# A change to a kernel

A Trainium2 kernel in raw Bass. Each change is traced through the code before it is run; then its result is given, and at the end why.

## The inputs

The reference program's inputs, by name, type and shape:

~~~text
x: float32 [64, 32, 512]
condB_codebook: float32 [64]
itok_Bx16_0_63: int32 [64, 16]
itok_B_207_1644: int32 [64]
L0_cond_weight: float32 [512, 512]
L0_cond_scale_log: float32 [512, 4, 1]
L0_cond_lora_A: float32 [64, 512]
L0_cond_lora_B: float32 [512, 64]
L1_cond_Wq: float32 [4096, 512]
L1_cond_Wk: float32 [1024, 512]
L1_cond_Wv: float32 [1024, 512]
L1_cond_Wo: float32 [512, 4096]
L1_cond_q_norm_w: float32 [128]
L1_cond_k_norm_w: float32 [128]
L1_cond_k_cache: float32 [64, 32, 8, 128]
L1_cond_v_cache: float32 [64, 32, 8, 128]
~~~

## The kernel

This version passes the check below. Parts that the changes do not touch are left out, as marked.

~~~python
import concourse.bass as bass
from concourse import mybir
from concourse.alu_op_type import AluOpType as ALU
from contextlib import ExitStack
ACT = mybir.ActivationFunctionType
AX = mybir.AxisListType
F32 = mybir.dt.float32
F16 = mybir.dt.float16
BF16 = mybir.dt.bfloat16
I32 = mybir.dt.int32
U32 = mybir.dt.uint32
P = 128
B, S, HID = 64, 32, 512
D, HQ, HK = 128, 32, 8
REP = HQ // HK
PAGES, PSIZE, NPP = 64, 32, 16
L = NPP * PSIZE
NKEY = L + S
TILES = B * S // P
BPT = P // S
HALVES = 2
KVH = HK // HALVES
QHH = KVH * REP
IC = HID // P
CH = L // P
UPT = BPT * KVH
GROUPS = KVH + 2
# ... lines 28 to 30 left out
NORMED = [0, 1, 3, 4, 5]
QUERY_GROUPS = len(NORMED) - 1
PPC = P // PSIZE
# ... lines 34 to 37 left out
OWN = QHH
PIECES = (GROUPS + KVH) * 4
PIECE_SLOTS = list(range(1, OWN + 1)) + [UPT * t + sl for t in range(1, TILES) for sl in (1, 8, 13)][:PIECES]
NUM_CHUNK = 8
PASSES = [(c, a, b) for c in range(IC) for a, b in ((0, 0), (0, 1), (1, 0))]
NPASS = len(PASSES)
FIRST_PLAN = dict(
    proj={2 * k + 2 + i: (k, i) for k in range(GROUPS) for i in range(2)},
    squares={2 * k + 3: k for k in NORMED}, scale={2 * k + 4: k for k in NORMED},
    rope={2 * k + 4: k for k in NORMED}, add={2 * k + 5: k for k in NORMED},
    turn={2 * k + 5: k for k in NORMED}, turned={2 * k + 6: k for k in NORMED}, values=7)
TILE_PLAN = dict(
    proj={0: [(0, 0, 8)], 1: [(0, 8, 12), (1, 0, 4)], 2: [(1, 4, 12)], 3: [(2, 0, 8)], 4: [(2, 8, 12)],
          5: [(3, 0, 6)], 6: [(3, 6, 12)], 7: [(4, 0, 6)], 8: [(4, 6, 12)], 9: [(5, 0, 6)], 10: [(5, 6, 12)]},
# ... lines 52 to 58 stand in the diff
SCALE = 1.0 / D ** 0.5
NEG = -1e30
# ... lines 61 to 65 left out
def build(nc, x, codebook, block_table, seqlens, weight, scale_log, lora_A, lora_B,
# ... lines 67 to 77 left out
    wd_d = nc.dram_tensor("weights_split", (GROUPS + KVH, P, 4, 2 * HID), F16).ap()
# ... lines 79 to 82 left out
    with ctx:
# ... lines 84 to 100 left out
        kTn = sb("kTn", [P, 2, 2, KVH * P], F16)
# ... lines 102 to 110 left out
        wsrc = sb("wsrc", [P, 2, HID], F32)
        wdst = sb("wdst", [P, 2, HID], F16)
# ... lines 113 to 115 left out
        split = sb("split", [P, 2, HID], F16)
# ... lines 117 to 119 left out
        rows = sb("rows", [P, HALVES * NB4], U32)
        page_no = sb("page_no", [1, 2 * NUM_CHUNK * NPP], I32)
        ident = sb("ident", [P, P], F32)
# ... lines 123 to 132 left out
        WOp = pb("WOp", [P, 512], F32)
        TRp = pb("TRp", [P, 512], F32)
# ... lines 135 to 145 stand in the diff
            "proj_done", "sq_done", "var_done", "rstd_done", "scaled", "rope_part", "rope_done",
            "tr_done", "tr_hi", "tr_lo", "split_high", "split_low", "keys_turned", "vn_hi", "vn_lo", "y_done", "yin_loaded", "y_stored", "xT_loaded")}
        G = type("G", (), block_sems)
# ... lines 149 to 151 left out
        wsrc_loaded = [G.wsrc_loaded_0, G.wsrc_loaded_1]
# ... lines 153 to 207 left out
        negident = p5[:, 0, :]
# ... lines 209 to 213 left out
        vin = [pf[:, 2048:3072], pf[:, 3072:4096], v5[:, 0, :, :].rearrange("p b n -> p (b n)").bitcast(F32)]
        kst = [pages[:, c0:c0 + 1024].rearrange("p (q h l n) -> p q h l n", q=PPC, h=KVH, l=2) for c0 in (8192, 9216, 14336, 15360)]
        vst = [pages[:, 10240 + 2048 * r:10240 + 2048 * (r + 1)].rearrange("p (f l n) -> p f l n", f=HALVES, l=2) for r in range(2)]
# ... lines 217 to 241 left out
        NC = PAGES // PPC
        NI = NC * HALVES
        with nc.Block() as block:
            def bank_ready(phase, k):
                return (G.pair_sums, 3 * phase + k + 1) if k < 3 else (G.summed, NP * (phase + 1))
            @block.sync
            def _(sp):
# ... lines 249 to 255 stand in the diff
                sp.dma_start(cbc[:, 0:1], codebook[0:NCB - 1].rearrange("(n o) -> n o", o=1)).then_inc(G.codebook_loaded, 16)
                sp.dma_start(cbc[:, 1:2], codebook[1:NCB].rearrange("(n o) -> n o", o=1)).then_inc(G.codebook_loaded, 16)
                sp.dma_start(lB, lora_B.rearrange("(c p) r -> p c r", p=P)).then_inc(G.lora_loaded, 16)
                sp.dma_start(lA, lora_A).then_inc(G.lora_loaded, 16)
                sp.dma_start(slog.rearrange("p (c g) -> p c g", c=4), scale_log.rearrange("(c p) g o -> p c (g o)", p=P)).then_inc(G.loaded, 16)
                sp.dma_start(wgt.rearrange("p (c i) -> p c i", c=4), weight.rearrange("(c p) i -> p c i", p=P)).then_inc(G.weight_loaded, 16)
# ... lines 262 to 268 left out
                sp.dma_start(bt_raw, page_list.to_broadcast([P, B * NPP])).then_inc(G.pages_loaded, 16)
                load(1)
                sp.wait_ge(G.norm_done_first, 1)
                load(2)
                for c in range(NC):
                    for f in range(HALVES):
                        n = HALVES * c + f
# ... lines 276 to 282 stand in the diff
                        load(c + 3)
                sp.wait_ge(G.pages_bounded, 2)
# ... lines 285 to 290 left out
                for done in vst_stored:
                    sp.wait_ge(done, 16 * NC // 2)
# ... lines 293 to 301 left out
            def _(pe):
                def turn(n):
# ... lines 304 to 307 left out
                    for h in range(KVH):
                        m = nc.tensor.matmul(t_bank[n % 3][:, h * P:(h + 1) * P], kin[c % 3][:, (f * KVH + h) * D:(f * KVH + h + 1) * D], ident[:, :],
                                             start=(h == 0), stop=(h == KVH - 1), is_transpose=True)
                    m.then_inc(G.kt_turned, 1)
                def rest(n):
# ... lines 313 to 324 stand in the diff
                    m = nc.tensor.transpose(TRp[0:64, c * P:(c + 1) * P], lB[:, c, :], ident[:, :])
                m.then_inc(G.lora_turned, 1)
                pe.wait_ge(G.lora_copied, 1)
                for c in range(4):
                    if c >= 2:
                        pe.wait_ge(G.delta_done, c - 1)
                    nc.tensor.matmul(PR[:, c % 2, :], lBT[:, c * P:(c + 1) * P], lA, start=True, stop=True).then_inc(G.deltas, 1)
                pe.wait_ge(G.sq_done, 1)
                nc.tensor.matmul(TRp[:, 0:NCB], tiny[0:63, 8:9].to_broadcast([63, P]), ident[0:63, 0:NCB], start=True, stop=True).then_inc(G.jump_turned, 1)
                turn(0)
                turn(1)
                turn(2)
# ... lines 337 to 344 stand in the diff
                    pe.wait_ge(G.diag_done, 2 * (j + 1) if phase == 0 else 2 * NP)
                    for k in range(4):
                        if phase == 1 and j == 0:
                            pe.wait_ge(G.sums_out, k + 1)
                        m = nc.tensor.matmul(q_bank[k], pair_weights[j], mask16[step % RING][:, k * 512:(k + 1) * 512], start=(j == 0), stop=(j == NP - 1))
                        if j == NP - 1 and k < 3:
                            m.then_inc(G.pair_sums, 1)
                    m.then_inc(G.summed, 1)
# ... lines 353 to 361 stand in the diff
                    pe.wait_ge(G.sums_out, 4 + k + 1)
                    nc.tensor.matmul(q_bank[k], joined[0], sums[0][k], start=True, stop=False)
                    nc.tensor.matmul(q_bank[k], joined[1], sums[1][k], start=False, stop=True).then_inc(G.bank_joined, 1)
                for k in range(4):
                    pe.wait_ge(G.weff_done, k + 1)
# ... lines 367 to 374 left out
            def _(a):
                def keys_high(n):
# ... lines 377 to 379 left out
                    nc.scalar.activation(kst[n % 4][:, :, :, 0, :], t_bank[n % 3].rearrange("p (h q n) -> p q h n", h=KVH, q=PPC), ACT.Copy).then_inc(G.kt_hi, 1)
                def keys_low(n):
                    a.wait_ge(G.kt_rest, n + 1)
                    nc.scalar.activation(kst[n % 4][:, :, :, 1, :], t_bank[n % 3].rearrange("p (h q n) -> p q h n", h=KVH, q=PPC), ACT.Copy).then_inc(G.kt_lo, 1)
                def values_high(c):
                    a.wait_ge(vin_loaded[c % 3], 16 * (c // 3 + 1))
# ... lines 386 to 394 stand in the diff
                def sums_out(phase, k):
                    a.wait_ge(*bank_ready(phase, k))
                    nc.scalar.activation(sums[phase][k], q_bank[k], ACT.Copy).then_inc(G.sums_out, 1)
                a.wait_ge(G.lora_turned, 1)
                nc.scalar.activation(lBT, TRp[0:64, :], ACT.Copy).then_inc(G.lora_copied, 1)
                for c in range(4):
                    a.wait_ge(G.deltas, c + 1)
                    nc.scalar.activation(delta[:, c * HID:(c + 1) * HID], PR[:, c % 2, :], ACT.Copy, scale=LORA_SCALE).then_inc(G.delta_done, 1)
# ... lines 403 to 406 left out
                a.wait_ge(G.norm_done_first, 1)
                for phase in range(2):
                    rows_of = norm[64 * phase:64 * phase + 64, :]
                    for half in range(2):
# ... lines 411 to 418 stand in the diff
                    phase, j = divmod(step, NP)
                    if phase == 0 and j + AHEAD < NP:
                        weights_of_pair(j + AHEAD)
                    if phase == 1 and j == 0:
                        for k in range(4):
                            sums_out(0, k)
                    if step == 36:
# ... lines 426 to 428 left out
                        nc.scalar.activation(cs[:, :, 0, :], ak.rearrange("p (t f) -> p t f", t=TILES), ACT.Sin, bias=halfpi, scale=-1.0).then_inc(G.trig_done, 1)
                    if step in (47, 50, 56, 59):
                        place = (47, 50, 56, 59).index(step)
                        w, h8 = place // 2, place % 2
# ... lines 433 to 435 left out
                    if step % 2 == 0 and step // 2 + 2 < NI:
# ... lines 437 to 448 stand in the diff
                for k in range(4):
                    a.wait_ge(G.weff_turned, k + 1)
                    nc.scalar.activation(weT[:, :, 0, k * P:(k + 1) * P], t_bank[(NI + k) % 3].rearrange("p (c n) -> p c n", c=IC), ACT.Copy, scale=WS).then_inc(G.weff_hi, 1)
            @block.vector
            def _(v):
# ... lines 454 to 538 left out
                v.wait_ge(G.loaded, 16)
# ... lines 540 to 555 left out
                v.wait_ge(G.weight_loaded, 16)
                for c in range(4):
                    cols = slice(c * HID, (c + 1) * HID)
                    v.wait_ge(G.delta_done, c + 1)
                    V.tensor_tensor(norm[:, cols], wgt[:, cols], delta[:, cols], ALU.add).then_inc(G.norm_sum, 1)
                for c in range(4):
                    cols = slice(c * HID, (c + 1) * HID)
                    v.wait_ge(G.norm_sum, c + 1)
                    m = V.tensor_tensor(norm[:, cols].rearrange("p (g i) -> p g i", i=P), norm[:, cols].rearrange("p (g i) -> p g i", i=P),
                                        rscale_t[:, 4 * c:4 * c + 4].rearrange("p (g o) -> p g o", o=1).to_broadcast([P, 4, P]), ALU.mult)
                m.then_inc(G.norm_done_first, 1)
                v.wait_ge(G.jump_turned, 1)
                V.tensor_copy(jump2[0:64, :], TRp[0:64, 0:NCB:2])
# ... lines 569 to 574 stand in the diff
                    phase, j = divmod(step, NP)
                    if step >= RING:
                        v.wait_ge(G.summed, step - RING + 1)
                    if j == 0:
                        v.wait_ge(rows_paired[phase], 2 * 16)
# ... lines 580 to 585 stand in the diff
                        v.wait_ge(G.mask_table, 16)
                        V.tensor_copy(seq_colf, seq_col).then_inc(G.mask_table, 1)
# ... lines 588 to 590 left out
                def weff_low(k):
                    v.wait_ge(G.weff_hi, k + 1)
                    V.scalar_tensor_tensor(weT[:, :, 1, k * P:(k + 1) * P], t_bank[(NI + k) % 3].rearrange("p (c n) -> p c n", c=IC), WS,
                                           weT[:, :, 0, k * P:(k + 1) * P], ALU.mult, ALU.subtract).then_inc(G.weff_lo, 1)
                for k in range(4):
                    c0, c1 = k * 512, (k + 1) * 512
                    a_ = acc[:, c0:c1]
                    v.wait_ge(G.bank_joined, k + 1)
                    V.scalar_tensor_tensor(a_, q_bank[k], base, norm[:, c0:c1], ALU.add, ALU.subtract).then_inc(G.weff_chain, 1)
                    v.wait_ge(G.weff_chain, 3 * k + 1)
                    V.tensor_tensor(a_, a_, norm[:, c0:c1], ALU.add).then_inc(G.weff_chain, 1)
                    v.wait_ge(G.weff_chain, 3 * k + 2)
                    V.tensor_tensor(a_.rearrange("p (g i) -> p g i", i=P), a_.rearrange("p (g i) -> p g i", i=P),
                                    scale_t[:, 4 * k:4 * k + 4].rearrange("p (g o) -> p g o", o=1).to_broadcast([P, 4, P]), ALU.mult).then_inc(G.weff_chain, 1)
                    v.wait_ge(G.weff_chain, 3 * k + 3)
                    V.tensor_tensor(a_, a_, delta[:, c0:c1], ALU.add).then_inc(G.weff_done, 1)
# ... lines 607 to 671 left out
        def load_numbers(sp, chunk):
            first = 2 + chunk * NUM_CHUNK
            n = min(NUM_CHUNK, HALVES * B - first)
            place = chunk % 2 * NUM_CHUNK
            sp.dma_start(page_no[0:1, place * NPP:(place + n) * NPP], page_row[:, first * NPP:(first + n) * NPP]).then_inc(G.numbers_loaded, 16)
        def load_pages(sp, numbers, buf, which=range(NPP)):
# ... lines 678 to 686 left out
        def load_new_values(sp, tile):
            for place, part in enumerate((0, 1, 0)):
                sp.dma_start(v5[place * S:(place + 1) * S, tile % 2, :, :], vn_d[tile % 2, part].rearrange("(b p) n -> p b n", b=BPT)).then_inc(v5_loaded[tile % 2], 16)
        def load_xT(sp, tile):
            sp.dma_start(xT[:, :, :, :].rearrange("p c l n -> p (c l n)"), xT_d[tile % TILES]).then_inc(G.xT_loaded, 16)
        def load_table(sp, tile):
            sp.dma_start(rope_s[:, :], rope_d[tile % TILES]).then_inc(G.table_loaded, 16)
# ... lines 694 to 703 stand in the diff
            sp.dma_start(Wt[:, :].rearrange("p (c n) -> p c n", c=IC * 2)[:, :, GROUP_COL[k]:GROUP_COL[k] + HID], wd_d[k].rearrange("p c (l n) -> p (c l) n", l=2)).then_inc(wt_loaded[k], 16)
        def load_output_group(sp, g):
            sp.dma_start(WoT[:, 4 * g:4 * g + 4, :, :].rearrange("p c l n -> p (c l n)"), wd_d[GROUPS + g].rearrange("p c n -> p (c n)")).then_inc(wot_loaded[g], 16)
# ... lines 707 to 709 left out
        def first_block():
# ... lines 711 to 728 left out
            with nc.Block() as block:
# ... lines 730 to 859 left out
                def _(a):
# ... lines 861 to 884 left out
                    def scale_heads(k):
                        m_ = norm_no(k)
                        a.wait_ge(G.rstd_done, 2 * (m_ + 1))
                        for j in range(4):
                            m = nc.scalar.activation(qn[:, m_ % 2, j * D:(j + 1) * D], bank(k)[:, j * D:(j + 1) * D], ACT.Copy,
                                                     scale=rstd[m_ % 2][:, j:j + 1])
# ... lines 891 to 978 left out
                def _(g):
                    def root(k):
                        m_ = norm_no(k)
                        g.wait_ge(G.var_done, m_ + 1)
                        nc.gpsimd.tensor_scalar(rstd[m_ % 2], var[m_ % 2], 1.0 / D, EPS * WS * WS, ALU.mult, ALU.add).then_inc(G.rstd_done, 1)
# ... lines 984 to 1003 left out
        def tile_block(tts, proj, wo):
            NT = len(tts)
            NU = UPT * NT
            NB = BPT * NT
            FLUSH = 4
            plan = TILE_PLAN
# ... lines 1010 to 1019 stand in the diff
            def bank(k):
# ... lines 1021 to 1025 left out
            with nc.Block() as block:
                def rotated(tt, k, part):
                    nt = 1 - tt
# ... lines 1029 to 1032 left out
                def _(sp):
# ... lines 1034 to 1040 left out
                    load_numbers(sp, 1)
                    load_table(sp, 1)
# ... lines 1043 to 1049 stand in the diff
                        if batch < NB:
                            chunk, place = divmod(batch - 2, NUM_CHUNK)
                            if place == 0 and chunk >= 1:
                                sp.wait_ge(G.numbers_loaded, 16 * chunk)
                                if 2 + (chunk + 1) * NUM_CHUNK < NB:
                                    load_numbers(sp, chunk + 1)
                            numbers = page_numbers(chunk % 2 * NUM_CHUNK + place)
# ... lines 1057 to 1067 stand in the diff
                                load_piece(sp, own)
                                own += 1
# ... lines 1070 to 1072 left out
                            sp.wait_ge(G.qk_done, KVH * (past + 1))
                        if batch < NB:
                            for part in (range(0, 5), range(5, 10), range(10, NPP)):
                                load_pages(sp, numbers, batch % KBUFS, part)
                                if own < OWN + 2 and (past >= 0 or own < 4):
                                    sp.wait_ge(G.w_turned, own - 1)
                                    load_piece(sp, own)
# ... lines 1080 to 1085 stand in the diff
                            sp.wait_ge(G.vn_lo, ti + 1)
                            store_new_values(sp, ti + 1)
                        if b == 2 and ti + 1 < NT:
                            if ti >= 1:
                                sp.wait_ge(G.pv_done, UPT * ti)
# ... lines 1091 to 1098 left out
                        if ti == TILES - 2:
                            for k in ((0, 1), (2, 3), (4, 5), ())[b]:
                                sp.wait_ge(G.w_stored, 16 * 4 * (k + 1))
                                sp.wait_ge(G.proj_done, GROUPS * ti + k + 1)
                                load_group(sp, k)
                        if ti == TILES:
                            for g, parts in (((), (), ((0, 4),), ((1, 6), (2, 7), (3, 9)))[b]):
                                sp.wait_ge(G.w_stored, 16 * PIECES)
                                sp.wait_ge(G.wo_part, NWO * wo.index(ti) + parts)
                                load_output_group(sp, g)
                    for buf in range(KBUFS):
                        sp.wait_ge(k_loaded[buf], 16 * NPP * sum(n % KBUFS == buf for n in range(2, NB)))
# ... lines 1111 to 1115 left out
                def _(pe):
                    c5_out = Op[:, P:2 * P]
                    def scores(u):
                        tt, b, h, par = unit(u)
# ... lines 1120 to 1144 left out
                    def values(u):
                        tt, b, h, par = unit(u)
# ... lines 1147 to 1162 left out
                        nc.tensor.matmul(o, v5[:, tt, b, h * D:(h + 1) * D], p5[:, u % 2, :], start=False, stop=True).then_inc(G.pv_done, 1)
                    def project(ti, tt, k, m0, m1):
# ... lines 1165 to 1176 left out
                        for i in range(m0, m1):
                            c, xl, wl = PASSES[i]
                            m = nc.tensor.matmul(bank(k), xT[:, c, xl, :], Wp[:, c, wl, GROUP_COL[k]:GROUP_COL[k] + HID], start=(i == 0), stop=(i == NPASS - 1))
                        if m1 == NPASS:
                            m.then_inc(G.proj_done, 1)
                    def turn_rotated(ti, k, sl):
                        m_ = norm_no(ti, k)
# ... lines 1184 to 1204 stand in the diff
                        if first == 0 and n >= 1:
                            pe.wait_ge(G.y_done, n)
                        if ready or first == 0:
                            pe.wait_ge(G.o_lo, ready or UPT * ti)
                        if first == 0 and ti == 1:
                            pe.wait_ge(G.w_lo, OWN)
# ... lines 1211 to 1216 left out
                        m.then_inc(G.wo_part, 1)
                    for s, tt, sl in slots:
# ... lines 1219 to 1222 left out
                        if ti in proj:
                            for k, m0, m1 in plan["proj"].get(sl, ()):
                                project(ti, tt, k, m0, m1)
                        late = sl in plan["proj"]
                        if ti in wo and sl in plan["wo"] and not late:
                            output(ti, tt, *plan["wo"][sl])
# ... lines 1229 to 1231 left out
                            turn_new(s - 2)
                        if ti in wo and sl in plan["wo"] and late:
# ... lines 1234 to 1240 stand in the diff
                            turn_probs(s - 2)
                        if s > NU:
                            group = s - NU - 1
                            output(NT, tts[0], 4 * group, 4 * group + 4, NU - KVH + 1 + group)
# ... lines 1245 to 1247 left out
                    for group in (2, 3):
                        output(NT, tts[0], 4 * group, 4 * group + 4, NU - KVH + 1 + group)
                @block.scalar
                def _(a):
                    c5_out = Op[:, P:2 * P]
                    def new_probs(u):
# ... lines 1254 to 1256 left out
                        nc.scalar.activation(p5[:, u % 2, :], c5_out, ACT.Copy).then_inc(G.p5_done, 1)
                    def probs_high(u):
# ... lines 1259 to 1261 left out
                        nc.scalar.activation(pts[:, u % 2, 0, :], PTp[:, :], ACT.Copy).then_inc(G.pt_hi, 1)
                    def exps(u):
# ... lines 1264 to 1266 left out
                        nc.scalar.activation(masked[:, u % 3, :], masked[:, u % 3, :], ACT.Exp, bias=nmax[u % 2], scale=-1.0, accum_out=psum_row[u % 2]).then_inc(G.exp_done, 1)
                    def o_high(u):
                        tt, b, h, par = unit(u)
# ... lines 1270 to 1287 left out
                    def scale_heads(ti, k):
# ... lines 1289 to 1292 left out
                        for j in range(4):
                            m = nc.scalar.activation(qn[:, m_ % 2, j * D:(j + 1) * D], bank(k)[:, j * D:(j + 1) * D], ACT.Copy,
                                                     scale=rstd[m_ % 2][:, j:j + 1])
                        m.then_inc(G.scaled, 1)
                    def new_values(ti, tt):
# ... lines 1298 to 1300 left out
                        nc.scalar.activation(vn[:, 0, :], bank(2), ACT.Copy, scale=1.0 / WS).then_inc(G.vn_hi, 1)
                    def rotated_high(ti, tt, k):
                        if k == 0:
                            a.wait_ge(G.rope_done, norm_no(ti, k) + 1)
                            if ti >= 1:
                                a.wait_ge(G.keys_turned, 16 * ti)
                            nc.scalar.activation(split[:, 0, :], qr[:, norm_no(ti, k) % 2, :], ACT.Copy).then_inc(G.split_high, 1)
                            return
                        a.wait_ge(G.tr_done, turn_no(ti, k) + 1)
# ... lines 1310 to 1319 stand in the diff
                            o_high(s - 4)
                        if s >= 3:
                            new_probs(s - 3)
                        if ti in proj and sl in plan["turned"]:
                            rotated_high(ti, tt, plan["turned"][sl])
                        if s - 1 in piece_at:
                            piece_high(piece_at[s - 1])
# ... lines 1327 to 1329 left out
                        if ti in proj:
                            if sl in plan["scale"]:
                                scale_heads(ti, plan["scale"][sl])
                            if sl in plan["squares"]:
                                squares(ti, plan["squares"][sl])
                            if sl == plan["values"]:
                                new_values(ti, tt)
                            if sl == plan["keys"]:
                                a.wait_ge(G.split_low, ti + 1)
                                a.dma_start(kTn[:, 1 - tt, :, :].rearrange("p l (h n) -> p (l h) n", h=KVH), split[:, :, :].rearrange("p l n -> p (l n)"), transpose=True).then_inc(G.keys_turned, 16)
                    for s in range(NU, NU + FLUSH):
                        o_high(s - 4)
                        if s - 3 < NU:
                            new_probs(s - 3)
                        if s - 2 < NU:
                            probs_high(s - 2)
                @block.vector
                def _(v):
                    V = nc.vector
                    def maxima(u):
                        tt, b, h, par = unit(u)
# ... lines 1351 to 1361 left out
                    def probs_low(u):
                        v.wait_ge(G.pt_hi, u + 1)
                        V.tensor_tensor(pts[:, u % 2, 1, :], PTp[:, :], pts[:, u % 2, 0, :], ALU.subtract).then_inc(G.pt_lo, 1)
# ... lines 1365 to 1369 left out
                    def o_low(u):
                        tt, b, h, par = unit(u)
# ... lines 1372 to 1377 left out
                    def rotate(ti, tt, k):
# ... lines 1379 to 1383 left out
                        if m_ >= 2 and kb == 0:
                            v.wait_ge(G.split_low, before + 1)
# ... lines 1386 to 1398 left out
                    def rotated_low(ti, tt, k):
                        if k == 0:
                            v.wait_ge(G.split_high, ti + 1)
                            V.tensor_tensor(split[:, 1, :], qr[:, norm_no(ti, k) % 2, :], split[:, 0, :], ALU.subtract).then_inc(G.split_low, 1)
# ... lines 1403 to 1406 left out
                        V.tensor_tensor(dst, src, high, ALU.subtract).then_inc(G.tr_lo, 1)
                    def new_values_low(ti, tt):
                        v.wait_ge(G.vn_hi, ti + 1)
                        V.scalar_tensor_tensor(vn[:, 1, :], bank(2), 1.0 / WS, vn[:, 0, :], ALU.mult, ALU.subtract).then_inc(G.vn_lo, 1)
                    def residual(ti):
                        n = wo.index(ti)
                        v.wait_ge(G.wo_part, NWO * (n + 1) if ti < NT else NWO * n + QHH // 4)
                        v.wait_ge(G.yin_loaded, 16 * (n + 1))
# ... lines 1415 to 1421 stand in the diff
                            normalise(s - 1)
                        if s >= 4:
                            o_low(s - 4)
                        maxima(s)
                        if ti in proj:
                            if sl in plan["turned"]:
                                rotated_low(ti, tt, plan["turned"][sl])
                            if sl == plan["values_low"]:
# ... lines 1430 to 1448 left out
                def _(g):
                    def root(ti, k):
                        m_ = norm_no(ti, k)
                        g.wait_ge(G.var_done, m_ + 1)
                        nc.gpsimd.tensor_scalar(rstd[m_ % 2], var[m_ % 2], 1.0 / D, EPS * WS * WS, ALU.mult, ALU.add).then_inc(G.rstd_done, 1)
# ... lines 1454 to 1459 left out
                    def new_columns(u):
# ... lines 1461 to 1467 left out
                        nc.gpsimd.tensor_tensor(n5[:, u % 2, 2 * S:3 * S], new, n5[:, u % 2, 0:S], ALU.subtract).then_inc(G.n5_done, 1)
                    for s, tt, sl in slots:
                        ti = s // UPT
                        if ti in proj and sl in plan["root"]:
                            root(ti, plan["root"][sl])
                        if s >= 1:
                            new_columns(s - 1)
                        if ti in proj and sl in plan["add"]:
                            add_rotated(ti, plan["add"][sl])
                        m, place = divmod(s - 3, KVH)
# ... lines 1478 to 1484 stand in the diff
                        g.wait_ge(v_loaded[par], 16 * CH * sum(n % 2 == par for n in range(2, NB)))
# ... lines 1486 to 1488 left out
        tile_block([t % 2 for t in range(ALL_TILES)], proj=range(ALL_TILES - 1), wo=range(1, ALL_TILES + 1))
# ... lines 1490 to 1509 left out
~~~

## The check

Each version is built for the chip and then run in the instruction-level simulator with its race detector on. The run must end, and the outputs must be finite and agree with the reference within bounds. A version can fail by a data race, a semaphore race, a deadlock, NaN or inf, wrong values, a read of memory that it has not written, or a refusal by the build. The simulator fills memory that was never written with NaN and refuses most reads of bytes that still belong to an earlier tile.

## Change 1, to the kernel above

~~~diff
--- before.py
+++ after.py
@@ -52,7 +52,7 @@
     squares={1: 0, 3: 1, 6: 3, 8: 4, 10: 5}, values=5, values_low=6,
     root={2: 0, 4: 1, 7: 3, 9: 4, 11: 5}, scale={2: 0, 4: 1, 7: 3, 9: 4, 11: 5},
     rope={3: 0, 5: 1, 8: 3, 10: 4, 12: 5}, add={4: 0, 6: 1, 9: 3, 11: 4, 13: 5},
-    keys=14, turn={6: 1, 10: 3, 12: 4, 14: 5}, turned={6: 0, 7: 1, 11: 3, 13: 4, 15: 5},
+    keys=12, turn={6: 1, 10: 3, 12: 4, 14: 5}, turned={6: 0, 7: 1, 11: 3, 13: 4, 15: 5},
     wo={4: (0, 1), 7: (1, 2), 8: (2, 3), 9: (3, 4), 11: (4, 7), 12: (7, 9), 13: (9, 12), 14: (12, 14), 15: (14, 16)})
 WS = 64.0
 EPS = 1e-6
@@ -135,11 +135,11 @@
         PR = pb("PR", [P, 2, 512], F32)
         block_sems = {n: sem(n) for n in (
             "loaded", "codebook_loaded", "tables_loaded", "positions", "angles", "abs_done", "trig_done", "table_part", "table_done", "bank_summed", "weff_turned", "weff_hi", "weff_lo", "const_done", "chain_v", "chain_g", "chain_a", "pe_done", "evac_hi", "evac_lo", "jump_turned", "x_first", "stage_first", "stage_loaded_0", "stage_loaded_1",
-            "table_loaded", "wsrc_loaded_0", "wsrc_loaded_1", "w_turned", "w_hi", "w_lo", "w_stored", "wo_part",
+            "table_loaded", "wsrc_loaded_0", "wsrc_loaded_1", "w_turned", "w_hi", "w_lo", "w_stored", "w_moved", "wo_part",
             "wt_loaded_0", "wt_loaded_1", "wt_loaded_2", "wt_loaded_3", "wt_loaded_4", "wt_loaded_5", "wot_loaded_0", "wot_loaded_1", "wot_loaded_2", "wot_loaded_3", "x_loaded_0", "x_loaded_1", "x_loaded_2", "x_loaded_3", "xa_done", "xa_hi", "xa_lo", "mm_done", "x1_done", "xb_done", "xb_hi", "xb_lo", "x1_stored_0", "x1_stored_1", "xT_stored_0", "xT_stored_1", "table_stored",
             "k_loaded_0", "k_loaded_1", "k_loaded_2", "v_loaded_0", "v_loaded_1", "numbers_loaded",
             "mask_loaded_0", "mask_loaded_1", "mask_table", "mask_stored", "mask16_done", "diag_done", "summed", "kin_0", "kin_1", "kin_2", "vin_0", "vin_1", "vin_2", "kt_turned", "kt_hi", "kt_lo", "v_hi", "v_lo",
-            "kst_0", "kst_1", "kst_2", "kst_3", "kt_rest", "v_rest", "lora_loaded", "weight_loaded", "pages_loaded", "lora_turned", "lora_copied", "deltas", "delta_done", "norm_sum", "norm_done_first", "steps_ready", "rows_paired_0", "rows_paired_1", "pair_sums", "sums_out", "bank_joined", "vst_0", "vst_1", "weff_done", "weff_chain",
+            "kst_0", "kst_1", "kst_2", "kst_3", "kt_rest", "v_rest", "v_lo_second", "lora_loaded", "weight_loaded", "pages_loaded", "lora_turned", "lora_copied", "deltas", "delta_done", "norm_sum", "norm_done_first", "steps_ready", "rows_paired_0", "rows_paired_1", "pair_sums", "sums_out", "bank_joined", "vst_0", "vst_1", "weff_done", "weff_chain",
             "qk_done", "max_done", "exp_done", "rinv_done", "norm_done",
             "n5_high", "n5_done", "c5_done", "p5_done", "v5_loaded_0", "v5_loaded_1", "pages_bounded", "pages_stored", "vn_stored", "v5_zero",
             "pt_done", "pt_hi", "pt_lo", "pv_done", "o_hi", "o_lo",
@@ -249,7 +249,8 @@
                 def load(c):
                     if c >= 3:
                         sp.wait_ge(G.kt_turned, 2 * (c - 2))
-                        sp.wait_ge(G.v_lo, 2 * (c - 2))
+                        sp.wait_ge(G.v_lo, c - 2)
+                        sp.wait_ge(G.v_lo_second, c - 2)
                     sp.dma_start(kin[c % 3], k_chunks[c]).then_inc(kin_loaded[c % 3], 16)
                     sp.dma_start(vin[c % 3], v_chunks[c]).then_inc(vin_loaded[c % 3], 16)
                 sp.dma_start(cb_raw, codebook.rearrange("(o n) -> o n", o=1).to_broadcast([P, NCB])).then_inc(G.codebook_loaded, 16)
@@ -276,7 +277,8 @@
                         sp.wait_ge(G.kt_lo, n + 1)
                         sp.dma_start(kT_d[f * PAGES + PPC * c:f * PAGES + PPC * (c + 1), :, :].rearrange("q d x -> d q x"),
                                      kst[n % 4].rearrange("p q h l n -> p q (h l n)")).then_inc(kst_stored[n % 4], 16)
-                    sp.wait_ge(G.v_lo, 2 * (c + 1))
+                    sp.wait_ge(G.v_lo, c + 1)
+                    sp.wait_ge(G.v_lo_second, c + 1)
                     sp.dma_start(v_d[c * P * HALVES:(c + 1) * P * HALVES, :].rearrange("(p f) x -> p f x", f=HALVES),
                                  vst[c % 2].rearrange("p f l n -> p f (l n)")).then_inc(vst_stored[c % 2], 16)
                     if c + 3 < NC:
@@ -313,12 +315,12 @@
                     pe.wait_ge(G.kt_hi, n + 1)
                     nc.tensor.matmul(t_bank[n % 3].rearrange("p (h q n) -> p h q n", h=KVH, q=PPC), negident,
                                      kst[n % 4][:, :, :, 0, :].rearrange("p q h n -> p h q n"), start=False, stop=True, skip_group_check=True).then_inc(G.kt_rest, 1)
-                def values_rest(c, f):
+                def values_rest(c):
                     pe.wait_ge(G.v_hi, c + 1)
-                    if c + f >= 1:
-                        pe.wait_ge(G.v_lo, 2 * c + f)
-                    nc.tensor.matmul(TRp[:, :], ident[:, :], vin[c % 3][:, f * HID:(f + 1) * HID], start=True, stop=False)
-                    nc.tensor.matmul(TRp[:, :], negident, vst[c % 2][:, f, 0, :], start=False, stop=True).then_inc(G.v_rest, 1)
+                    if c >= 1:
+                        pe.wait_ge(G.v_lo, c)
+                    nc.tensor.matmul(TRp[:, :], ident[:, :], vin[c % 3][:, 0:HID], start=True, stop=False)
+                    nc.tensor.matmul(TRp[:, :], negident, vst[c % 2][:, 0, 0, :], start=False, stop=True).then_inc(G.v_rest, 1)
                 pe.wait_ge(G.lora_loaded, 2 * 16)
                 pe.wait_ge(G.const_done, 2)
                 for c in range(4):
@@ -337,8 +339,7 @@
                 pe.wait_ge(G.const_done, 3)
                 rest(0)
                 pe.wait_ge(G.steps_ready, 1)
-                values_rest(0, 0)
-                values_rest(0, 1)
+                values_rest(0)
                 for step in range(STEPS):
                     phase, j = divmod(step, NP)
                     pe.wait_ge(G.mask16_done, step + 1)
@@ -353,9 +354,7 @@
                     if step % 2 == 0 and step // 2 + 1 < NI:
                         rest(step // 2 + 1)
                     if step % 4 == 2 and step // 4 + 1 < NC:
-                        values_rest(step // 4 + 1, 0)
-                    if step % 4 == 0 and 1 <= step // 4 < NC:
-                        values_rest(step // 4, 1)
+                        values_rest(step // 4 + 1)
                     if step % 2 == 1 and step // 2 + 3 < NI:
                         turn(step // 2 + 3)
                 for k in range(4):
@@ -386,9 +385,9 @@
                     if c >= 2:
                         a.wait_ge(vst_stored[c % 2], 16 * (c // 2))
                     nc.scalar.activation(vst[c % 2][:, :, 0, :], vin[c % 3].rearrange("p (f n) -> p f n", f=HALVES), ACT.Copy).then_inc(G.v_hi, 1)
-                def values_low(c, f):
-                    a.wait_ge(G.v_rest, 2 * c + f + 1)
-                    nc.scalar.activation(vst[c % 2][:, f, 1, :], TRp[:, :], ACT.Copy).then_inc(G.v_lo, 1)
+                def values_low(c):
+                    a.wait_ge(G.v_rest, c + 1)
+                    nc.scalar.activation(vst[c % 2][:, 0, 1, :], TRp[:, :], ACT.Copy).then_inc(G.v_lo, 1)
                 def weights_of_pair(j):
                     nc.scalar.activation(pair_weights[j][:, 0:P // 2], stacked[:, 0:P // 2], ACT.Copy, scale=jump2[:, j:j + 1]).then_inc(G.diag_done, 1)
                     nc.scalar.activation(pair_weights[j][:, P // 2:P], stacked[:, 0:P // 2], ACT.Copy, scale=jump2_lo[:, j:j + 1]).then_inc(G.diag_done, 1)
@@ -411,8 +410,7 @@
                         a.dma_start(pair_rows[phase][64 * half:64 * half + 64, :], rows_of).then_inc(rows_paired[phase], 16)
                 a.wait_ge(G.steps_ready, 1)
                 a.wait_ge(G.const_done, 4)
-                values_low(0, 0)
-                values_low(0, 1)
+                values_low(0)
                 for j in range(AHEAD):
                     weights_of_pair(j)
                 for step in range(STEPS):
@@ -437,12 +435,10 @@
                         keys_high(step // 2 + 2)
                     if step % 2 == 1 and step // 2 + 1 < NI:
                         keys_low(step // 2 + 1)
-                    if step % 4 == 1 and 1 <= step // 4 < NC:
-                        values_low(step // 4, 1)
                     if step % 4 == 1 and step // 4 + 1 < NC:
                         values_high(step // 4 + 1)
                     if step % 4 == 3 and step // 4 + 1 < NC:
-                        values_low(step // 4 + 1, 0)
+                        values_low(step // 4 + 1)
                 for k in range(4):
                     sums_out(1, k)
                 a.wait_ge(G.table_stored, 64)
@@ -569,6 +565,10 @@
                 link(V.tensor_copy(jump2[64:128, :], TRp[64:128, 1:NCB:2]))
                 link(V.tensor_copy(jump2_hi, jump2))
                 V.tensor_tensor(jump2_lo, jump2, jump2_hi, ALU.subtract).then_inc(G.steps_ready, 1)
+                def second_low(c):
+                    v.wait_ge(G.v_hi, c + 1)
+                    V.tensor_tensor(vst[c % 2][:, 1, 1, :], vin[c % 3][:, HID:2 * HID], vst[c % 2][:, 1, 0, :], ALU.subtract).then_inc(G.v_lo_second, 1)
+                second_low(0)
                 for step in range(6):
                     angles(step)
                 for step in range(STEPS):
@@ -580,6 +580,8 @@
                     V.tensor_scalar(mask16[step % RING], pair_rows[phase], thr2[:, j:j + 1], None, ALU.is_gt).then_inc(G.mask16_done, 1)
                     if step in (1, 3):
                         angles(6 + step // 2)
+                    if step % 4 == 3 and step // 4 + 1 < NC:
+                        second_low(step // 4 + 1)
                     if 38 <= step <= 52 and step % 2 == 0:
                         tables((step - 38) // 2)
                     if step == 54:
@@ -694,10 +696,15 @@
         def load_piece(sp, p):
             half, q = (0, p + 4 * GROUPS) if p < OWN else (1, p - OWN)
             sp.dma_start(wsrc[:, p % 2, :].rearrange("p (c n) -> p c n", c=4), weight_source(half, q // 4)[:, :, q % 4 * P:(q % 4 + 1) * P]).then_inc(wsrc_loaded[p % 2], 16)
+        def far_turned(p):
+            return wsrc[:, p % 2, :].bitcast(F16)
+        def turn_far_piece(sp, p):
+            sp.dma_start(far_turned(p).rearrange("p (c n) -> p c n", c=8), wdst[:, :, :].rearrange("p l n -> p (l n)"), transpose=True).then_inc(G.w_moved, 16)
         def store_piece(sp, p):
-            sp.dma_start(wd_d[(p - OWN) // 4, :, (p - OWN) % 4, :], wdst[:, :, :].rearrange("p l n -> p (l n)")).then_inc(G.w_stored, 16)
-        def piece_bank(p):
-            return WOp[:, :] if p < OWN else TRp[:, :]
+            sp.wait_ge(G.w_moved, 16 * (p - OWN + 1))
+            sp.dma_start(wd_d[(p - OWN) // 4, :, (p - OWN) % 4, :], far_turned(p)).then_inc(G.w_stored, 16)
+        def piece_source(p):
+            return WOp[:, :] if p < OWN else wsrc[:, p % 2, :]
         def piece_dest(p, part):
             return WoT[:, p, part, :] if p < OWN else wdst[:, part, :]
         def load_group(sp, k):
@@ -1010,10 +1017,6 @@
             slots = [(s, tts[s // UPT], s % UPT) for s in range(UPT * NT)]
             NWO = len(plan["wo"])
             piece_at = {g: p for p, g in enumerate(PIECE_SLOTS)}
-            def pieces_before(slot):
-                return sum(g < slot for g in piece_at)
-            def turns_before(slot):
-                return sum(UPT * t + sl < slot for t in proj for sl in plan["turn"])
             def unit(u):
                 tt = tts[u // UPT]
                 return tt, (u % UPT) // KVH, u % KVH, (u // KVH) % 2
@@ -1043,7 +1046,7 @@
                     load_y(0)
                     load_piece(sp, 0)
                     load_piece(sp, 1)
-                    pieces, own = OWN, 2
+                    pieces, stored, loaded, own = OWN, OWN, OWN, 2
                     for batch in range(2, NB + 1):
                         past = batch - KBUFS
                         ti, b = divmod(past, BPT)
@@ -1057,11 +1060,13 @@
                         if past >= 0:
                             sp.wait_ge(G.max_done, KVH * (past + 1))
                             load_mask(sp, past + 2)
+                            while loaded < min(stored, OWN + PIECES - 2):
+                                sp.wait_ge(G.w_stored, 16 * (loaded - OWN + 1))
+                                load_piece(sp, loaded + 2)
+                                loaded += 1
                             while pieces < OWN + PIECES and PIECE_SLOTS[pieces] + 2 <= KVH * (past + 1):
                                 sp.wait_ge(G.w_lo, pieces + 1)
-                                store_piece(sp, pieces)
-                                if pieces + 2 < OWN + PIECES:
-                                    load_piece(sp, pieces + 2)
+                                turn_far_piece(sp, pieces)
                                 pieces += 1
                             if own < OWN + 2:
                                 sp.wait_ge(G.w_turned, own - 1)
@@ -1080,6 +1085,9 @@
                                     own += 1
                         if past < 0:
                             continue
+                        while stored < pieces:
+                            store_piece(sp, stored)
+                            stored += 1
                         if b == 0 and ti - 1 in wo:
                             load_y(wo.index(ti - 1) + 1)
                         if b == 1 and ti + 1 < NT:
@@ -1184,21 +1192,15 @@
                         pe.wait_ge(G.rope_done, m_ + 1)
                         if turn_no(ti, k) >= 1:
                             pe.wait_ge(G.tr_lo, turn_no(ti, k))
-                        turned = pieces_before(UPT * ti + sl)
-                        if turned:
-                            pe.wait_ge(G.w_lo, turned)
                         for c in range(4):
                             m = nc.tensor.transpose(TRp[:, c * P:(c + 1) * P], qr[:, m_ % 2, c * P:(c + 1) * P], ident[:, :])
                         m.then_inc(G.tr_done, 1)
                     def turn_piece(p):
-                        turns = turns_before(PIECE_SLOTS[p]) if p >= OWN else 0
                         pe.wait_ge(wsrc_loaded[p % 2], 16 * (p // 2 + 1))
-                        if turns:
-                            pe.wait_ge(G.tr_lo, turns)
                         if p >= 1:
                             pe.wait_ge(G.w_lo, p)
                         for c in range(4):
-                            m = nc.tensor.transpose(piece_bank(p)[:, c * P:(c + 1) * P], wsrc[:, p % 2, c * P:(c + 1) * P], ident[:, :])
+                            m = nc.tensor.transpose(WOp[:, c * P:(c + 1) * P], wsrc[:, p % 2, c * P:(c + 1) * P], ident[:, :])
                         m.then_inc(G.w_turned, 1)
                     def output(ti, tt, first, last, ready=0):
                         n = wo.index(ti)
@@ -1234,7 +1236,7 @@
                             output(ti, tt, *plan["wo"][sl])
                         if ti in proj and sl in plan["turn"]:
                             turn_rotated(ti, plan["turn"][sl], sl)
-                        if s in piece_at:
+                        if s in piece_at and piece_at[s] < OWN:
                             turn_piece(piece_at[s])
                     for s in range(NU, NU + FLUSH - 1):
                         if s - 2 < NU:
@@ -1310,10 +1312,13 @@
                         src, dst = rotated(tt, k, 0)
                         nc.scalar.activation(dst, src, ACT.Copy).then_inc(G.tr_hi, 1)
                     def piece_high(p):
-                        a.wait_ge(G.w_turned, p + 1)
+                        if p < OWN:
+                            a.wait_ge(G.w_turned, p + 1)
+                        else:
+                            a.wait_ge(wsrc_loaded[p % 2], 16 * (p // 2 + 1))
                         if p > OWN:
-                            a.wait_ge(G.w_stored, 16 * (p - OWN))
-                        nc.scalar.activation(piece_dest(p, 0), piece_bank(p), ACT.Copy, scale=WS).then_inc(G.w_hi, 1)
+                            a.wait_ge(G.w_moved, 16 * (p - OWN))
+                        nc.scalar.activation(piece_dest(p, 0), piece_source(p), ACT.Copy, scale=WS).then_inc(G.w_hi, 1)
                     for s, tt, sl in slots:
                         ti = s // UPT
                         if s >= 4:
@@ -1415,7 +1420,7 @@
                         V.scalar_tensor_tensor(y[:, :], WOp[:, :], 1.0 / WS, y[:, :], ALU.mult, ALU.add).then_inc(G.y_done, 1)
                     def piece_low(p):
                         v.wait_ge(G.w_hi, p + 1)
-                        V.scalar_tensor_tensor(piece_dest(p, 1), piece_bank(p), WS, piece_dest(p, 0), ALU.mult, ALU.subtract).then_inc(G.w_lo, 1)
+                        V.scalar_tensor_tensor(piece_dest(p, 1), piece_source(p), WS, piece_dest(p, 0), ALU.mult, ALU.subtract).then_inc(G.w_lo, 1)
                     for s, tt, sl in slots:
                         ti = s // UPT
                         if s >= 1:
@@ -1478,7 +1483,7 @@
                         if 1 <= m < NB - 1:
                             if place == 0:
                                 g.wait_ge(G.pv_done, KVH * m)
-                            for c in ((0, 1), (2,), (3,), ())[place]:
+                            for c in ((0, 1), (2, 3), (), ())[place]:
                                 gather(m + 1, c)
                     new_columns(NU - 1)
                     for par in range(2):
~~~

### Trace

**1. Hunks in order.**
- a. `keys=14` becomes `keys=12`: ScalarE's transposing DMA `split` to `kTn` (`keys_turned`).
- b. New semaphores `w_moved`, `v_lo_second`.
- c. SP `load(c)` and the `vst` store wait on `v_lo` and `v_lo_second`, one count per chunk.
- d. PE `values_rest(c)` and ScalarE `values_low(c)` handle half 0 only (`TRp`, `v_rest`, `v_lo`).
- e. New VectorE `second_low(c)` writes `vst[c % 2][:, 1, 1, :]`.
- f. New `far_turned`, `turn_far_piece` (SP transposing DMA `wdst` to `wsrc`), `store_piece` from `wsrc`, `piece_source`.
- g. `pieces_before`, `turns_before` and their PE waits are removed.
- h. The SP loop gains `stored`, `loaded`; loads are deferred.
- i. PE turns only pieces below `OWN`; `piece_high` and `piece_low` read `wsrc` for the others.
- j. GpSimd gathers chunk 3 at place 1 instead of place 2.

**2. Constants.** KVH=4, UPT=16, TILES=16, OWN=16, GROUPS=6, PIECES=40, NC=16, NI=32. Far piece 16+i sits at slot 17, 24, 29, 33, 40, 45 and so on; piece 55 (i=39) at 16·14+1=225.

**3. Value counts (c, d, e).** `v_lo` and `v_rest` rise once for c=0 and once for c=1..15, 16 in all. `second_low` has the same schedule as `values_low`, also 16. The last store waits for 16 on both. `load(3)` waits for 1 on both, so chunk 0's readers of `vin[0]` are done: `v_lo` follows `v_rest` (PE) and `v_hi`. Counts agree.

**4. Does `second_low(2)` overwrite `vst[0]` under store 0?** It waits `v_hi` ≥ 3, and `values_high(2)` waits `vst_stored[0]` ≥ 16 first. The same `v_hi` wait covers the `vin` load and the high half. `TRp` reuse is held by `pe.wait_ge(G.v_lo, c)`; c=0 follows `steps_ready`. Operands are SBUF only, fp32 minus f16 into f16.

**5. Cycle from `second_low`?** VectorE step 3 needs `v_hi` ≥ 2, from ScalarE step 1. ScalarE step 0 `keys_high(2)` needs `turn(2)`, step 1 `keys_low(1)` needs `rest(1)` in PE step 0, which needs `mask16_done` ≥ 1. In general VectorE step 4k+3 needs ScalarE 4k+1, which needs PE 4k and the SP store of chunk k−1, which needs VectorE 4k−5. All point backwards. `second_low(0)` needs `values_high(0)`, whose call is left out, as are lines 426 to 428 and 433 to 435.

**6. Far piece 16, by hand.** `piece_high(16)` runs at s=18, waits `wsrc_loaded[0]` ≥ 16·9=144. Buffer 0 takes pieces 0, 2, …, 16, nine loads. Pieces 16 and 17 load through the `own` path after `w_turned` ≥ 15 and 16; PE still raises `w_turned` 16 times. `wdst` is written under its name by `piece_high` and `piece_low`. SP turns it when 17+2 ≤ 4(past+1), past=4, after `w_lo` ≥ 17, so both readers of `wsrc[0]` are done before it is overwritten. The store follows in the same trip after `w_moved` ≥ 16. At past=5 `w_stored` ≥ 16 is awaited and piece 18 loads into buffer 0.

**7. Timing of later pieces.** Piece 17 (slot 24): high at s=25 waits `w_moved` ≥ 16, issued at past=4; turned at past=6. Piece 19 loads at past=7 (after `max_done` ≥ 32) and is needed at s=34: tight, but it needs only `maxima(31)`. Piece 18 (slot 29) turns at past=7, piece 20 loads at past=8, needed s=41. Piece 19 turns at past=8, piece 21 loads at past=9 (`max_done` ≥ 40), needed s=46. Piece 22 loads at past=11 (48), needed s=50. The last load is loaded=53, piece 55. One DMA per semaphore is in flight: each turn follows a `piece_high` that waited the earlier `w_moved`, and each store follows the awaited `w_stored` up to piece 54. Stores 54 and 55 have no such wait between them, but the later waits on `w_stored` for groups are at ti=14 (at most 16·24) and 16·40 in full. Store 54 issues at past=55, store 55 at past=56, `load_group(0)` at past=56 waits 64, long passed.

**8. Layout.** `wdst` flat is [128, 1024] f16, index (l, c, n). The destination view `p (c n) -> p c n`, c=8, receives block (l,c) transposed, the same form as the `kTn` DMA. `far_turned` flat is then (l, c·128+n), the order that `store_piece` stored before. Splitting into high and low is elementwise, so it commutes with the transpose. The dtype is 2 bytes, the destination SBUF, the queue SP: all legal for a DMA transpose. The alignment of `wsrc` is not traced here.

**9. Removed PE waits.** `TRp` no longer holds pieces, so `w_lo` in `turn_rotated` and `tr_lo` in `turn_piece` guarded a sharing that is gone. `WOp` keeps `pe.wait_ge(G.w_lo, p)` and `pe.wait_ge(G.w_lo, OWN)`.

**10. Are the two transpose streams ordered?** There are now two: ScalarE's keys DMA and SP's `turn_far_piece`. The Trainium skill, "DMA: Bandwidth & Descriptors", states that transposes from SP and from ACT in flight together can silently corrupt both destinations, unless the later waits for the earlier's full completion.
- Tile 1: piece 17 turns at past=6 (`max_done` ≥ 28). The keys DMA of tile 1 issues at s=28. ScalarE's last `w_moved` wait was at s=25, for piece 16 only; the wait for piece 17 (≥ 32) comes at s=30 in `piece_high(18)`.
- SP's waits before the turn are `max_done` ≥ 28 and `w_lo` ≥ 18. Neither implies `keys_turned` for tile 1, which ScalarE awaits only in `rotated_high` of tile 2, s=38.
- So both issue near slot 28 with no printed wait between them. Piece 18's turn at past=7 also lacks a wait on `keys_turned`. The pattern repeats for tiles 1 to 13.
The two DMAs touch different bytes (`split`/`kTn` against `wdst`/`wsrc`), so this is a conflict on the crossbar and not on an address. Whether the simulator or builder reports it, the Trainium skill does not say.

**11. `keys=12`.** The DMA waits `split_low` ≥ ti+1, raised at slot 6. It writes `kTn[:, 1 - tt]`, last read in the previous tile's units; ScalarE at slot 12 has passed `exps` and `o_high(s - 4)` of this tile. The readers' waits are left out; twelve slots separate them. Reuse of `split` keeps its `keys_turned` wait.

**12. Gather.** Chunk 3 moves one slot earlier, still behind `g.wait_ge(G.pv_done, KVH * m)` at place 0 on the same queue. The number of gathers per batch stays 4, matching `16 * CH`.

**13. Weighing.** Counts, buffer reuse, layout and deadlock checks close in steps 3 to 9, 11 and 12. Step 10 stays open: two transposing DMAs from different queues with no semaphore between them, on every schedule from tile 1. The lack of order is certain; its detection is not, since no bytes are shared. The forecast is that the unordered pair is reported as a race, with a pass as the next most likely result.

Verdict before the run: it fails with a data race (chance of passing: 40 in 100).

### Result

The version failed with a data race.

~~~text
RaceCondition: Serialization hazard (transpose DMA then transpose DMA): the earlier instruction completes at semaphore $132 >= 32 and engine Activation has only waited for $132 >= 16 when the current instruction issues; two descriptor streams (different issuing engines or SWDGE queues) may have crossbar transposes in flight at the same time. On trn2 both complete with status ok while whole source rows can land in the wrong columns of both destinations. Make that engine wait for the value the earlier instruction completes at, its full completion count: a smaller count, or waiting only until the earlier instruction has issued, is not enough.
Earlier instruction:
I-4289 :  SP DmaTransposeAnt wait:S[w_lo]>=18 out=[dt.float16@wsrc_set+1024:[[2048, 128], [128, 8], [1, 128]]] in=[dt.float16@wdst_set:[[1024, 128], [1, 1024]]] tile_src_rows=16 tile_src_cols=128  update:S[w_moved]+=16
Current instruction:
I-40940 : ACT DmaTransposeAnt wait:S[split_low]>=2 out=[dt.float16@kTn_set:[[2048, 128], [128, 8], [1, 128]]] in=[dt.float16@split_set:[[1024, 128], [1, 1024]]] tile_src_rows=16 tile_src_cols=128  update:S[keys_turned]+=16
~~~

## Trying a fix

Step 10 found it: SP's `turn_far_piece` for piece 17 completes at `w_moved` 32 ($132), while Activation, having waited only for 16, issues tile 1's `kTn` transpose. Issuing the far turns from ScalarE gives one stream, ordering both directions; a wait before `keys_turned` alone would not.

~~~diff
--- before.py
+++ after.py
@@ -1066,6 +1066,4 @@
                                 loaded += 1
                             while pieces < OWN + PIECES and PIECE_SLOTS[pieces] + 2 <= KVH * (past + 1):
-                                sp.wait_ge(G.w_lo, pieces + 1)
-                                turn_far_piece(sp, pieces)
                                 pieces += 1
                             if own < OWN + 2:
@@ -1322,4 +1320,7 @@
                     for s, tt, sl in slots:
                         ti = s // UPT
+                        if s - 3 in piece_at and piece_at[s - 3] >= OWN:
+                            a.wait_ge(G.w_lo, piece_at[s - 3] + 1)
+                            turn_far_piece(a, piece_at[s - 3])
                         if s >= 4:
                             o_high(s - 4)
~~~

Both transposes now issue from ScalarE, so no second stream remains in this loop. `w_lo` covers both writers of `wdst`, and each turn precedes the next `piece_high`, at least two slots later. SP still stores after `w_moved`. The new risk is a cycle: SP may wait for ScalarE's slot g + 3 before going on, but its later loads likely serve later slots. The left-out place of `piece_low` and a hidden second fault weigh against it. Chance of passing: 77 in 100.

The patched version passed the check.

The run confirms that with both transposes on ScalarE the check finds no hazard and no cycle; the patched version was not run on a chip. It cures the fault. "ordering both directions" claims too much: one stream needs no such order. "no second stream remains in this loop" and the place of `piece_low` rest on left-out lines. SP's own issue of the turns is given up. Mutual waits on `keys_turned` and `w_moved` could also mend it, but were not run.

## Why change 1 failed

The rule comes from the Trainium skill, "DMA: Bandwidth & Descriptors": transposes issued from SP and from ACT are separate streams, and the later must wait for the earlier's full completion count. In the passing kernel the `kTn` DMA was the only printed transposing DMA, because `turn_piece` turned the far pieces on PE. On a chip, both transposes can complete with status ok while whole source rows land in the wrong columns of both destinations.

The trace in hindsight. Step 10 decided it and holds: it named the pair that the check later reported. The result settles the doubt of steps 10 and 13, since the simulator reports a crossbar conflict although no bytes are shared. The patched version keeps the value split, the deferred loads, the layout, `keys=12` and the gather, which supports steps 3 to 9, 11 and 12 in the simulator only, with the far turn of steps 6 and 7 now issued from ScalarE. Step 7 is wrong that the load of piece 19 "needs only `maxima(31)`": it also waits for `w_stored` ≥ 32, the store of piece 17. Step 3 rested on the unprinted `STEPS`, step 5 on the unprinted first `values_high` call, step 11 on the unprinted readers of `kTn`.

To carry over. When a change adds a DMA with `transpose=True`, list every other transposing DMA, gathers with transpose included, and its issuing engine. If two streams (SP, ACT or a GpSimd queue) issue them in the same stretch, check that whenever one stream follows another, its first transpose waits for the earlier stream's full completion count, even when the buffers are disjoint.
